# A change to a kernel

A Trainium2 kernel in raw Bass. Each change is traced through the code before it is run; then its result is given, and at the end why.

## The inputs

From the reference program:

~~~python
kernel_name = 'mk_flamingo_gated_d1_seqx_r4_269d28'
~~~

The reference program's inputs, by name, type and shape:

~~~text
x: float32 [4, 512, 512]
ctx_1024: float32 [4, 512, 256]
g_xattn: float32 [1]
g_ffn: float32 [1]
L0_xattn_Wq: float32 [512, 512]
L0_xattn_bq: float32 [512]
L0_xattn_Wk: float32 [256, 512]
L0_xattn_bk: float32 [512]
L0_xattn_Wv: float32 [256, 512]
L0_xattn_bv: float32 [512]
L0_xattn_Wkv_dca: float32 [256, 1024]
L0_xattn_bkv_dca: float32 [1024]
L0_xattn_qn_w: float32 [32]
L0_xattn_qn_b: float32 [32]
L0_xattn_kn_w: float32 [32]
L0_xattn_kn_b: float32 [32]
L0_xattn_kn_dca_w: float32 [32]
L0_xattn_kn_dca_b: float32 [32]
L0_xattn_Wo: float32 [512, 512]
L0_xattn_bo: float32 [512]
L0_ffn_gate_W_packed: int32 [4096, 256]
L0_ffn_gate_scales: float32 [4096, 16]
L0_ffn_up_W_packed: int32 [4096, 256]
L0_ffn_up_scales: float32 [4096, 16]
L0_ffn_down_W_packed: int32 [512, 2048]
L0_ffn_down_scales: float32 [512, 128]
~~~

## The kernel

This version passes the check below. Parts that the changes do not touch are left out, as marked.

~~~python
from contextlib import ExitStack
import concourse.bass as bass
from concourse import mybir
F32 = mybir.dt.float32
F16 = mybir.dt.float16
BF16 = mybir.dt.bfloat16
I32 = mybir.dt.int32
U32 = mybir.dt.uint32
U16 = mybir.dt.uint16
U8 = mybir.dt.uint8
ALU = mybir.AluOpType
ACT = mybir.ActivationFunctionType
AX = mybir.AxisListType
P = 128
B, S, D = 4, 512, 512
H, HD = 16, 32
KD, DCA = 256, 16
SM = S - DCA
F = 4096
TT = S // P
KT = D // P
YT = KD // P
NC = F // P
LASTM = SM - (TT - 1) * P
VW = 3 * HD + 1
QW = 3 * HD
KW = QW + 2
EPS_X, EPS_H = 1e-5, 1e-6
SCALE = HD ** -0.5
WS = 4
R = 2
GU = 2 * 2 * KT * P
WCH = GU + 2 * D
GR = NC * 16 // P
SG = 2 * GR + TT
UG, UD = NC, NC // 2
POW2 = 0x7F800000
TINY = 2.0 ** -40
W_UP = 2.0 ** 10
# ... lines 40 to 45 stand in the diff
TP_M = TP_K + H
TP_C = TP_M + H
TP_L = TP_C + TT
TP_N = TP_L + 2 * TT
SA_Q = 0
SA_KV = SA_Q + TT
SA_A = SA_KV + 2 * TT
SA_O = SA_A + TT * H
SA_U = SA_O + TT
SA_N = SA_U + NC
SB_B = 0
SB_G = TT * H
SB_N = SB_G + NC
def block_kernel(nc, x, ctx, g_xattn, g_ffn, Wq, bq, Wk, bk, Wv, bv, Wkv_dca, bkv_dca, qn_w, qn_b,
                 kn_w, kn_b, knd_w, knd_b, Wo, bo, gW, gS, uW, uS, dW, dS, out):
    wscratch = nc.dram_tensor("wscratch", [NC, P, WCH], F16, kind="Internal").ap()
    with ExitStack() as stack:
        def sb(name, shape, dt):
            return stack.enter_context(nc.sbuf_tensor(name, shape, dt))
        def psum(name, shape, dt):
            return stack.enter_context(nc.psum_tensor(name, shape, dt))
        def sem(name):
            return stack.enter_context(nc.semaphore(name))
# ... lines 69 to 71 left out
        wq = sb("wq", [P, KT, D], F32)
        wkv = sb("wkv", [P, YT, 2 * D], F32)
        wdca = sb("wdca", [P, YT, 2 * D], F32)
        wo = sb("wo", [P, KT, D], F32)
        bq_b = sb("bq_b", [P, D], F32)
        bkv_b = sb("bkv_b", [P, 2, 2 * D], F32)
        bo_b = sb("bo_b", [P, D], F32)
# ... lines 79 to 83 left out
        kmask = sb("kmask", [P, 2, 2], F32)
        mhalf = sb("mhalf", [P, TT * H], F32)
        qk_p2 = sb("qk_p2", [P, 4], F32)
        exp_scale = sb("exp_scale", [P, 1], F32)
        dg = sb("dg", [P, NC], F32)
        mu = sb("mu", [P, NC], F32)
        out_scale = sb("out_scale", [P, 1], F32)
        scales = sb("scales", [P, SG * P], F32)
# ... lines 92 to 97 left out
        x_sb = sb("x_sb", [P, TT, D], F32)
        xn = sb("xn", [P, TT, D], F32)
        bst = sb("bst", [P, TT, 6], F32)
        mv = sb("mv", [P, TT, 2], F32)
        rstd = sb("rstd", [P, TT], F32)
        y_sb = sb("y_sb", [P, TT, KD], F32)
# ... lines 104 to 113 stand in the diff
        vv = sb("vv", [P, TT, H, VW], BF16)
# ... lines 115 to 121 stand in the diff
        gl = sb("gl", [P, R, S], F32)
        it = sb("it", [P, R, S], F32)
        ihl = sb("ihl", [P, R, 2, S], F16)
        xhl = sb("xhl", [P, R, 2, D], F16)
        ost = sb("ost", [P, R, D], F32)
        qT, kT = qkT[:, 0, :, :], qkT[:, 1, :, :]
        wst = qkT[:, :, :, :].rearrange("p a h t -> p (a h t)")[:, 0:WS * WCH].rearrange("p (s n) -> p s n", s=WS)
        xT = xnT[:, :, :].rearrange("p k t -> p (k t)").bitcast(F16).rearrange("p (l k t) -> p l k t", l=2, k=KT)
        cen = phl[:, :, :, :, :].rearrange("p r l k t -> p (r l k t)").bitcast(F32).rearrange(
            "p (a t d) -> p a t d", a=2, t=TT)
        codes = phl[:, 0, :, :, :].rearrange("p l k t -> p (l k t)").bitcast(I32).rearrange(
            "p (s k c) -> p s k c", s=4, k=4)
        codesb = phl[:, 1, 0, 0:2, :].bitcast(BF16)
        codes16 = phl[:, 1, 0, 2:4, :].bitcast(U16)
# ... lines 136 to 147 stand in the diff
        ringO = psum("ringO", [P, R, 512], F32)
        ringT = psum("ringT", [P, R, 512], F32)
        ringT16 = ringT[:, :, :].bitcast(F16)
        ringOb = ringO[:, :, :].bitcast(BF16)
# ... lines 152 to 161 left out
        s_stc = sem("s_stc")
        s_ct = sem("s_ct")
        s_c16 = sem("s_c16")
        s_ss = sem("s_ss")
# ... lines 166 to 171 stand in the diff
        s_xn = sem("s_xn")
# ... lines 173 to 180 stand in the diff
        s_pl = sem("s_pl")
        s_pv = sem("s_pv")
        s_of = sem("s_of")
        s_ctx = sem("s_ctx")
        s_l2 = sem("s_l2")
        s_load = [sem(f"s_load{i}") for i in range(WS)]
        s_wused = sem("s_wused")
# ... lines 188 to 190 left out
        s_ost = sem("s_ost")
        s_out = [sem(f"s_out{i}") for i in range(R)]
# ... lines 193 to 196 left out
        def acc(tt):
            return ringO[:, tt, :] if tt < R else ringT[:, tt - R, :]
# ... lines 199 to 232 left out
        def _(sp):
            for n in range(R):
                sp.sem_inc(s_wst[n], 16)
                sp.sem_inc(s_out[n], 16)
# ... lines 237 to 239 left out
            sp.dma_start(sd[:, :, :], dS.rearrange("(t p) k -> p t k", p=P)).then_inc(s_scales, 16)
# ... lines 241 to 243 left out
            def codes_gu(j, r, slot):
                sp.dma_start(codes[:, slot, 0:2, :].rearrange("p k c -> p (k c)"), gWv[j, r]).then_inc(s_code[slot], 16)
                sp.dma_start(codes[:, slot, 2:4, :].rearrange("p k c -> p (k c)"), uWv[j, r]).then_inc(s_code[slot], 16)
            def codes_d(j, slot):
                sp.dma_start(codes[:, slot, 0:2, :], dWv[j][:, 0:2]).then_inc(s_code[slot], 16)
                sp.dma_start(codes[:, slot, 2:4, :], dWv[j][:, 2:4]).then_inc(s_code[slot], 16)
            for n in range(4):
# ... lines 251 to 256 stand in the diff
                sp.wait_ge(s_wf, u + (1 + R))
                sp.dma_start(wscratch[c][:, 0:GU], whl[:, n % R, :]).then_inc(s_wst[n % R], 16)
            with sp.Fori(0, UG // 4 - 1) as q:
                for n in range(4):
                    sp.wait_ge(s_cb, 4 * q + (n + 1))
                    codes_gu(2 * q + (2 + n // 2), n % 2, n)
                    store_gu(4 * q + n, 4 * q + n, n)
            for n in range(4):
                sp.wait_ge(s_cb, UG - 4 + n + 1)
                codes_d(n, n)
                store_gu(UG - 4 + n, UG - 4 + n, n)
            def store_d(j, u, n):
                sp.wait_ge(s_wf, u + (1 + R))
                for r in range(2):
                    sp.dma_start(wscratch[2 * j + r][:, GU:WCH], whl[:, n % R, r * 2 * D:(r + 1) * 2 * D]).then_inc(
                        s_wst[n % R], 16)
            with sp.Fori(0, UD // 4 - 1) as q:
                for n in range(4):
                    sp.wait_ge(s_cb, 4 * q + (UG + n + 1))
# ... lines 276 to 279 left out
            for n in range(R):
                sp.wait_ge(s_wst[n], 16 + 16 * UG // R + 32 * UD // R)
            def batch(b, last):
                heads = sp.snap(b * H + (H + R)) if not last else B * H + R
                with sp.Fori(0, NC // WS) as q:
                    for n in range(WS):
# ... lines 286 to 297 stand in the diff
            for n in range(R):
                sp.wait_ge(s_out[n], 16 + 16 * B * TT // R)
        @block.gpsimd
        def _(pool):
# ... lines 302 to 304 left out
            pool.memset(kmask[:, :, :], 0.0)
# ... lines 306 to 314 left out
            pool.affine_select(out=kmask[:, 1, 1:2], in_=kmask[:, 1, 1:2], compare_op=ALU.is_gt, fill=1.0,
# ... lines 316 to 318 left out
            pool.affine_select(out=spread, in_=spread, compare_op=ALU.is_ge, fill=0.0,
                               base=0, pattern=[[P, 16], [1, P]], channel_multiplier=-16)
            pool.drain()
            pool.affine_select(out=spread, in_=spread, compare_op=ALU.is_ge, fill=0.0,
# ... lines 323 to 329 stand in the diff
            def inverse_root(v, n, count):
# ... lines 331 to 346 stand in the diff
                        pool.tensor_tensor(ihl[:, n, 1, :], it[:, n, :], ihl[:, n, 0, :], ALU.subtract).then_inc(s_il, 1)
        @block.scalar
        def _(act):
            act.sem_inc(tp_free, R)
            act.sem_inc(sb_free, R)
            act.sem_inc(s_c16, R)
            act.sem_inc(s_ss, R)
            def cast_codes(q, n):
                act.wait_ge(s_code[n], q * 32 + 32)
                act.wait_ge(s_ct, q * 4 + (n + 1))
                act.activation(codesb[:, n % R, :],
                               codes[:, n, :, :].rearrange("p k c -> p (k c)").bitcast(U8)[:, 0:4 * 512:4],
                               ACT.Copy).then_inc(s_cb, 1)
            def codes_out(u, n):
                act.wait_ge(s_ct, u + (1 + R))
                act.wait_ge(s_wf, u + 1)
                act.activation(codes16[:, n % R, :], ringOb[:, n % R, 0:512], ACT.Copy).then_inc(s_c16, 1)
                act.activation(ssb[:, n % R, :, :, :].rearrange("p k l c -> p (k l c)"),
                               spread_ring(n).rearrange("p a b -> p (a b)"), ACT.Copy).then_inc(s_ss, 1)
            for i in range(3):
                act.wait_ge(s_st, i + 1)
                act.activation(sT[:, 4 * i:4 * i + 4, :, :].rearrange("p g l c -> p (g l c)"), turn_bank(i),
                               ACT.Copy).then_inc(s_stc, 1)
# ... lines 370 to 384 left out
            with act.Fori(0, B) as b:
                def tp_wait(i):
                    act.wait_ge(tp_full, b * TP_N + (i + 1))
                for tt in range(TT):
                    tp_wait(TP_X + tt)
                    act.activation(xnT[:, :, tt * P:(tt + 1) * P],
                                   ringT[:, tt % R, :].rearrange("p (k t) -> p k t", k=KT), ACT.Copy).then_inc(tp_free, 1)
                for tt in range(TT):
                    tp_wait(TP_Y + tt)
                    src = ringT[:, tt % R, 0:YT * P].rearrange("p (k t) -> p k t", k=YT)
                    if tt < TT - 1:
                        i = act.activation(yT[:, :, tt * P:(tt + 1) * P], src, ACT.Copy)
                    else:
# ... lines 398 to 431 stand in the diff
                                   ringT[:, tt % R, :].rearrange("p (k t) -> p k t", k=KT), ACT.Copy).then_inc(tp_free, 1)
                for tt in range(TT):
                    for l in range(2):
                        tp_wait(TP_L + 2 * tt + l)
                        act.activation(xT[:, l, :, tt * P:(tt + 1) * P],
                                       ringT16[:, l, 0:512].rearrange("p (k t) -> p k t", k=KT), ACT.Copy).then_inc(tp_free, 1)
                with act.Fori(0, NC // 2) as q:
                    for n in range(2):
                        act.wait_ge(sb_full, b * SB_N + q * 2 + (SB_G + n + 1))
                        act.wait_ge(sa_free, b * SA_N + q * 2 + (SA_U + n + 1))
                        act.activation(gl[:, n, :], ringB[:, n, :], ACT.Gelu_apprx_tanh,
                                       scale=dg[:, bass.ds(q * 2 + n, 1)]).then_inc(sb_free, 1)
                        act.wait_ge(sa_free, b * SA_N + q * 2 + (SA_U + n + 1 + R))
                        act.wait_ge(s_wused, b * NC + q * 2 + (n + 1 + WS - R))
                        act.activation(ihl[:, n, 0, :], it[:, n, :], ACT.Copy).then_inc(s_ih, 1)
        @block.tensor
        def _(pe):
            pe.sem_inc(s_ct, R)
            pe.sem_inc(s_pv, R)
            pe.sem_inc(s_wused, WS)
# ... lines 452 to 483 left out
            def batch(b):
                def tp_wait(i):
                    pe.wait_ge(tp_free, b * TP_N + (i + 1))
                def sa_wait(i):
                    pe.wait_ge(sa_free, b * SA_N + (i + 1))
                pe.wait_ge(s_ost, b * TT + 1)
                for tt in range(TT):
                    tp_wait(TP_X + tt)
                    pe.wait_ge(s_xn, b * TT + (tt + 1))
                    for k in range(KT):
                        i = pe.transpose(ringT[:, tt % R, k * P:(k + 1) * P], xn[:, tt, k * P:(k + 1) * P], ident[:, :])
                    i.then_inc(tp_full, 1)
                pe.wait_ge(s_y, b * 16 + 16)
                for tt in range(TT):
                    tp_wait(TP_Y + tt)
                    for k in range(YT):
                        i = pe.transpose(ringT[:, tt % R, k * P:(k + 1) * P], y_sb[:, tt, k * P:(k + 1) * P], ident[:, :])
                    i.then_inc(tp_full, 1)
                for tt in range(TT):
                    sa_wait(SA_Q + tt)
                    tp_wait(TP_X + tt + R)
                    for k in range(KT):
# ... lines 506 to 512 stand in the diff
                        last = tt == TT - 1
                        for k in range(YT):
                            i = pe.matmul(ringA[:, e, :], yT[:, k, tt * P:(tt + 1) * P], wkv[:, k, e * D:(e + 1) * D],
                                          start=(k == 0), stop=(k == YT - 1 and not last))
                        if last:
                            for k in range(YT):
                                w = wdca[:, k, :].rearrange("p (a h d) -> p h a d", a=2, h=H)
# ... lines 520 to 535 stand in the diff
                        pe.matmul(ringA[:, tt % R, :], qT[0:QW, bass.ds(h, 1), tt * P:(tt + 1) * P].rearrange("p a t -> p (a t)"),
                                  kT[0:QW, bass.ds(h, 1), :].rearrange("p a t -> p (a t)"),
                                  start=True, stop=True).then_inc(sa_full, 1)
                def turn_max(h, n):
                    pe.wait_ge(s_mneg, b * H + h + 1)
                    pe.wait_ge(tp_free, b * TP_N + h + (TP_M + 1))
                    for tt in range(TT):
                        i = pe.transpose(ringT16[QW:KW, n, tt * P:(tt + 1) * P], mneg[:, n, tt, :], ident16[:, :])
                    i.then_inc(tp_full, 1)
                def scores(h):
                    pe.wait_ge(tp_free, b * TP_N + h + (TP_M + 1 + R))
                    for k in range(TT):
                        pe.wait_ge(sb_free, b * SB_N + h * TT + (k + 1))
                        pe.matmul(ringB[:, k % R, :], kT[0:KW, bass.ds(h, 1), k * P:(k + 1) * P].rearrange("p a t -> p (a t)"),
# ... lines 550 to 556 stand in the diff
                            for l in range(2):
                                pe.matmul(ringO[:, 0, tt * VW:(tt + 1) * VW], phl[:, n, l, k, tt * P:(tt + 1) * P],
                                          vv[:, k, bass.ds(h, 1), :].rearrange("p a w -> p (a w)"),
                                          start=(k == 0 and l == 0), stop=(k == TT - 1 and l == 1))
                        for l in range(2):
                            i = pe.matmul(ringO[:, 1, tt * VW:(tt + 1) * VW], phl[:, n, l, TT - 1, tt * P:(tt + 1) * P],
                                          vd[:, bass.ds(h, 1), :].rearrange("p a w -> p (a w)"),
                                          start=(l == 0), stop=(l == 1))
                    i.then_inc(s_pv, 1)
                pe.wait_ge(tp_free, b * TP_N + (TP_M + R))
# ... lines 567 to 583 left out
                for tt in range(TT):
# ... lines 585 to 587 left out
                    i.then_inc(tp_full, 1)
                for tt in range(TT):
# ... lines 590 to 594 left out
                    i.then_inc(sa_full, 1)
                for tt in range(TT):
                    pe.wait_ge(s_l2, b * TT + (tt + 1))
                    for l in range(2):
                        tp_wait(TP_L + 2 * tt + l)
# ... lines 600 to 602 left out
                        i.then_inc(tp_full, 1)
                def gate_up(q, c, n):
                    w = wst[:, n % WS, 0:GU].rearrange("p (l m k c) -> p l m k c", l=2, m=2, k=KT)
                    pe.wait_ge(s_load[n % WS], b * (16 * NC // WS) + q * 16 + 16)
                    for m in range(2):
                        if m == 0:
                            pe.wait_ge(sb_free, b * SB_N + c + (SB_G + 1))
                            dst = ringB[:, n % R, :]
                        else:
                            pe.wait_ge(sa_free, b * SA_N + c + (SA_U + 1))
# ... lines 613 to 617 left out
                        i.then_inc(sb_full if m == 0 else sa_full, 1)
# ... lines 619 to 626 left out
                pe.wait_ge(tp_free, b * TP_N + (TP_N + R))
# ... lines 628 to 638 left out
                pe.sem_inc(s_dn, 1)
            with pe.Fori(0, B) as b:
                batch(b)
        @block.vector
        def _(dve):
# ... lines 644 to 650 stand in the diff
            dve.tensor_reduce(stat[:, 1:2], sd[:, :, :].rearrange("p t k -> p (t k)"), AX.X, ALU.max,
                              apply_absolute_value=True)
            dve.drain()
            dve.tensor_scalar(pgu[:, :, :], pgu[:, :, :], TINY, None, ALU.max)
# ... lines 655 to 658 left out
            dve.tensor_tensor(mprod[:, :], pgu[:, 0, :], pgu[:, 1, :], ALU.mult)
# ... lines 660 to 666 left out
            dve.tensor_tensor(sgu[:, :, :, :].rearrange("p m c k -> p (m c) k"), sgu[:, :, :, :].rearrange("p m c k -> p (m c) k"),
                              igu[:, :, :].rearrange("p m c -> p (m c)").unsqueeze(2).broadcast_to([P, 2 * NC, 16]),
                              ALU.mult).then_inc(s_stat, 1)
# ... lines 670 to 674 left out
            dve.reciprocal(stat[:, 4:6], stat[:, 2:4])
            dve.tensor_tensor(out_scale[:, :], stat[:, 2:3], stat[:, 3:4], ALU.mult)
            dve.drain()
# ... lines 678 to 691 stand in the diff
            dve.sem_inc(s_shl, 1)
            def weights(u, n, stores, down):
                dve.drain()
# ... lines 695 to 712 left out
                for l in range(2):
# ... lines 714 to 717 left out
                    i = dve.tensor_tensor(w, v, ssb[:, n % R, :, l, :].unsqueeze(2).broadcast_to([P, 4, 2, P]), ALU.mult)
                i.then_inc(s_wf, 1)
            done = 16 + 16 * UG // R
            with dve.Fori(0, UG // 4) as q:
                for n in range(4):
                    weights(4 * q + n, n, q * 32 + (16 + 16 * (n // R)), None)
            with dve.Fori(0, UD // 4) as q:
# ... lines 725 to 730 stand in the diff
                              apply_absolute_value=True)
            dve.drain()
            dve.tensor_scalar(qk_p2[:, 0:2], qk_p2[:, 0:2], TINY, None, ALU.max)
# ... lines 734 to 737 left out
            dve.scalar_tensor_tensor(exp_scale[:, :], qk_p2[:, 0:1], SCALE, qk_p2[:, 1:2], ALU.mult, ALU.mult)
            dve.drain()
            dve.tensor_scalar(qwb[:, :, :], qwb[:, :, :], qk_p2[:, 2:3], None, ALU.mult)
            dve.tensor_scalar(kwb[:, :, :, :].rearrange("p a b d -> p (a b d)"),
                              kwb[:, :, :, :].rearrange("p a b d -> p (a b d)"), qk_p2[:, 3:4], None, ALU.mult)
            for tt in range(TT):
                kind = tt // (TT - 1)
                dve.tensor_copy(cat[:, tt, :, QW:KW], kmask[:, kind, :].unsqueeze(1).broadcast_to([P, H, 2]))
                dve.tensor_copy(vv[:, tt, :, VW - 1:VW], kmask[:, kind, 0:1].unsqueeze(1).broadcast_to([P, H, 1]))
            dve.tensor_copy(vd[:, :, VW - 1:VW], kmask[:, 1, 1:2].unsqueeze(1).broadcast_to([P, H, 1]))
            dve.wait_ge(s_tanh, 1)
# ... lines 749 to 790 stand in the diff
                    dve.tensor_tensor(src, src, dst[:, :, 0:HD], ALU.subtract)
                    dve.drain()
# ... lines 793 to 836 stand in the diff
                        dve.wait_ge(sa_full, b * SA_N + h * TT + (SA_A + tt + 1))
                        dve.tensor_reduce(pmx[:, tt, :], ringA[:, tt % R, :].rearrange("p (g k) -> p g k", k=DCA),
                                          AX.X, ALU.max).then_inc(sa_free, 1)
                    dve.drain()
# ... lines 841 to 851 stand in the diff
                    o = ringO[:, :, 0:TT * VW].rearrange("p a (t w) -> p a t w", t=TT)
                    for a in range(2):
                        dve.tensor_reduce(osum[:, a, :, :], o[:, a, :, 0:3 * HD].rearrange("p t (w d) -> p t d w", w=3),
                                          AX.X, ALU.add)
                    dve.reciprocal(orec[:, :, :], o[:, :, :, VW - 1]).then_inc(s_of, 1)
                    dve.drain()
                    dve.tensor_tensor(osum[:, :, :, :].rearrange("p a t d -> p (a t) d"),
                                      osum[:, :, :, :].rearrange("p a t d -> p (a t) d"),
                                      orec[:, :, :].rearrange("p a t -> p (a t)").unsqueeze(2).broadcast_to([P, 2 * TT, HD]),
                                      ALU.mult)
                    dve.drain()
                    dve.tensor_tensor(xn[:, :, bass.ds(h * HD, HD)], osum[:, 0, :, :], osum[:, 1, :, :],
# ... lines 864 to 896 stand in the diff
                        dve.wait_ge(sb_free, b * SB_N + q * 2 + (SB_G + n + 1 + R))
# ... lines 898 to 908 stand in the diff
        'gate_W_packed', 'gate_scales', 'up_W_packed', 'up_scales', 'down_W_packed', 'down_scales')]
_OUTS = [((B, S, D), 'float32')]
def kernel(**inputs):
# ... lines 912 to 927 left out
~~~

## The check

Each version is built for the chip and then run in the instruction-level simulator with its race detector on. The run must end, and the outputs must be finite and agree with the reference within bounds. A version can fail by a data race, a semaphore race, a deadlock, NaN or inf, wrong values, a read of memory that it has not written, or a refusal by the build. The simulator fills memory that was never written with NaN and refuses most reads of bytes that still belong to an earlier tile.

## Change 1, to the kernel above

~~~diff
--- before.py
+++ after.py
@@ -40,6 +40,9 @@
 X_UP = 2.0 ** 8
 I_UP = 2.0 ** -10
 CODE = 2.0 ** 14
+PR = TT
+NV = 3 + TT
+OST = (0, 2, 3, 1)
 TP_X, TP_Y = 0, TT
 TP_Q = TP_Y + TT
 TP_K = TP_Q + H
@@ -104,10 +107,10 @@
         yT = sb("yT", [P, YT, S], F32)
         yTd = sb("yTd", [P, YT, P], F32)
         xnT = sb("xnT", [P, KT, S], F32)
-        t0 = sb("t0", [P, 2 * D], F32)
-        t1 = sb("t1", [P, D], F32)
-        t2 = sb("t2", [P, D], F32)
-        hsum = sb("hsum", [P, H], F32)
+        val = sb("val", [P, D], F32)
+        vald = sb("vald", [P, D], F32)
+        sq = sb("sq", [P, R, D], F32)
+        hsum = sb("hsum", [P, KT * H], F32)
         hrs = sb("hrs", [P, 2, TT, H], F32)
         cat = sb("cat", [P, TT, H, KW], F16)
         qkT = sb("qkT", [P, 2, H, S], F16)
@@ -115,7 +118,7 @@
         vd = sb("vd", [P, H, VW], BF16)
         pmx = sb("pmx", [P, TT, S // DCA], F32)
         mneg = sb("mneg", [P, R, TT, 2], F16)
-        pf = sb("pf", [P, R, S], F32)
+        pf = sb("pf", [P, PR, S], F32)
         phl = sb("phl", [P, R, 2, TT, S], F16)
         osum = sb("osum", [P, 2, TT, HD], F32)
         orec = sb("orec", [P, 2, TT], F32)
@@ -136,12 +139,11 @@
         nib = phl[:, 1, 1, 0:2, :].bitcast(U16)
         nibs = phl[:, 1, 1, 2:4, :].bitcast(U16)
         val16 = phl[:, 1, 1, 2:4, :]
-        ssb = pf[:, :, :].rearrange("p s n -> p (s n)").bitcast(F16).rearrange("p (s k l c) -> p s k l c", s=R, k=4, l=2)
+        ssb = pf[:, 0:R, :].rearrange("p s n -> p (s n)").bitcast(F16).rearrange("p (s k l c) -> p s k l c", s=R, k=4, l=2)
         free16 = qkT[:, :, :, :].rearrange("p a h t -> p (a h t)")
         spread = free16[:, 0:16 * P].rearrange("p (j c) -> p j c", j=16)
         shl = free16[:, 16 * P:16 * P + 2 * SG * P].rearrange("p (l n) -> p l n", l=2)
         sT = free16[:, 16 * P + 2 * SG * P:16 * P + 4 * SG * P].rearrange("p (g l c) -> p g l c", g=SG, l=2)
-        wf = xn[:, :, :].rearrange("p a b -> p (a b)")
         whl = xnT[:, :, :].rearrange("p k t -> p (k t)").bitcast(F16).rearrange("p (s n) -> p s n", s=R)
         ringA = psum("ringA", [P, R, 512], F32)
         ringB = psum("ringB", [P, R, 512], F32)
@@ -166,6 +168,7 @@
         s_wf = sem("s_wf")
         s_wst = [sem(f"s_wst{i}") for i in range(R)]
         s_x = sem("s_x")
+        s_xl = sem("s_xl")
         s_y = sem("s_y")
         s_var = sem("s_var")
         s_rstd = sem("s_rstd")
@@ -173,8 +176,11 @@
         tp_full, tp_free = sem("tp_full"), sem("tp_free")
         sa_full, sa_free = sem("sa_full"), sem("sa_free")
         sb_full, sb_free = sem("sb_full"), sem("sb_free")
+        s_cen = sem("s_cen")
+        s_sq = sem("s_sq")
         s_hn = sem("s_hn")
         s_cat = sem("s_cat")
+        s_hl = sem("s_hl")
         s_v = sem("s_v")
         s_mneg = sem("s_mneg")
         s_ph = sem("s_ph")
@@ -251,6 +257,7 @@
                 codes_gu(n // 2, n % 2, n)
             for dst, src in params:
                 sp.dma_start(dst, src).then_inc(s_par, 16)
+            sp.dma_start(xn[:, :, :], x[0].rearrange("(t p) d -> p t d", p=P)).then_inc(s_xl, 16)
             sp.dma_start(x_sb[:, :, :], x[0].rearrange("(t p) d -> p t d", p=P)).then_inc(s_x, 16)
             sp.dma_start(y_sb[:, :, :], ctx[0].rearrange("(t p) d -> p t d", p=P)).then_inc(s_y, 16)
             def store_gu(c, u, n):
@@ -286,12 +293,14 @@
                         sp.wait_ge(s_wused, b * NC + q * WS + (n + 1))
                         sp.wait_ge(s_pv, heads)
                         sp.dma_start(wst[:, n, :], wscratch[q * WS + n]).then_inc(s_load[n], 16)
-                for tt in range(TT):
-                    sp.wait_ge(s_ost, b * TT + (tt + 2))
-                    sp.dma_start(out[b, tt * P:(tt + 1) * P, :], ost[:, tt % R, :]).then_inc(s_out[tt % R], 16)
+                if not last:
+                    sp.dma_start(xn[:, :, :], x[b + 1].rearrange("(t p) d -> p t d", p=P)).then_inc(s_xl, 16)
+                    sp.dma_start(y_sb[:, :, :], ctx[b + 1].rearrange("(t p) d -> p t d", p=P)).then_inc(s_y, 16)
+                for i, tt in enumerate(OST):
+                    sp.wait_ge(s_ost, b * TT + (i + R + 1))
+                    sp.dma_start(out[b, tt * P:(tt + 1) * P, :], ost[:, i % R, :]).then_inc(s_out[i % R], 16)
                 if not last:
                     sp.dma_start(x_sb[:, :, :], x[b + 1].rearrange("(t p) d -> p t d", p=P)).then_inc(s_x, 16)
-                    sp.dma_start(y_sb[:, :, :], ctx[b + 1].rearrange("(t p) d -> p t d", p=P)).then_inc(s_y, 16)
             with sp.Fori(0, B - 1) as b:
                 batch(b, False)
             batch(B - 1, True)
@@ -323,7 +332,6 @@
                                base=15, pattern=[[-P, 16], [-1, P]], channel_multiplier=16)
             pool.drain()
             pool.memset(stat[:, 6:8], 0.0).then_inc(s_init, 1)
-            pool.sem_inc(s_pl, R)
             pool.sem_inc(s_il, R)
             pool.wait_ge(s_stat, 1)
             pool.partition_all_reduce(stat[:, 2:4], stat[:, 0:2], P, bass.bass_isa.ReduceOp.max).then_inc(s_allmax, 1)
@@ -331,16 +339,11 @@
                 pool.wait_ge(s_var, count)
                 pool.tensor_tensor(v, v, mhalf[:, 0:n], ALU.pow).then_inc(s_rstd, 1)
             with pool.Fori(0, B) as b:
-                inverse_root(rstd[:, :], TT, b * 4 + 1)
+                inverse_root(rstd[:, :], TT, b * NV + 1)
                 for a in range(2):
-                    inverse_root(hrs[:, a, :, :].rearrange("p t h -> p (t h)"), TT * H, b * 4 + (2 + a))
-                with pool.Fori(0, H // 2) as q:
-                    for n in range(2):
-                        for k in range(TT):
-                            pool.wait_ge(s_ph, b * (H * TT) + q * (2 * TT) + (n * TT + k + 1))
-                            pool.tensor_tensor(phl[:, n, 1, k, :], pf[:, k % R, :], phl[:, n, 0, k, :],
-                                               ALU.subtract).then_inc(s_pl, 1)
-                inverse_root(rstd[:, :], TT, b * 4 + 4)
+                    inverse_root(hrs[:, a, :, :].rearrange("p t h -> p (t h)"), TT * H, b * NV + (2 + a))
+                for tt in range(TT):
+                    inverse_root(rstd[:, tt:tt + 1], 1, b * NV + (4 + tt))
                 with pool.Fori(0, NC // 2) as q:
                     for n in range(2):
                         pool.wait_ge(s_ih, b * NC + 2 * q + (n + 1))
@@ -398,34 +401,52 @@
                         act.activation(yT[:, :, tt * P:SM], src[:, :, 0:LASTM], ACT.Copy)
                         i = act.activation(yTd[:, :, LASTM:P], src[:, :, LASTM:P], ACT.Copy)
                     i.then_inc(tp_free, 1)
-                for a, (tp, dup, rows) in enumerate(((TP_Q, 1, QW), (TP_K, 2, KW))):
+                def squares(i):
+                    act.wait_ge(s_cen, b * (2 * TT) + (i + 1))
+                    act.activation(sq[:, i % R, :], cen[:, i // TT, i % TT, :], ACT.Square).then_inc(s_sq, 1)
+                def high(a):
                     for tt in range(TT):
                         act.wait_ge(s_hn, b * (2 * TT) + (a * TT + tt + 1))
-                        act.activation(cat[:, tt, :, dup * HD:(dup + 1) * HD], cat[:, tt, :, 0:HD],
-                                       ACT.Copy).then_inc(s_cat, 1)
-                    with act.Fori(0, H // R) as q:
+                        c = cen[:, a, tt, :].rearrange("p (h d) -> p h d", h=H)
+                        hi = cat[:, tt, :, 0:QW].rearrange("p h (w d) -> p h w d", w=3)[:, :, 0:2 + a:1 + a, :]
+                        act.activation(hi, c.unsqueeze(2).broadcast_to([P, H, 2, HD]), ACT.Copy).then_inc(s_cat, 1)
+                def turned(a, start, heads):
+                    tp, rows = ((TP_Q, QW), (TP_K, KW))[a]
+                    with act.Fori(start // R, (start + heads) // R) as q:
                         for n in range(R):
                             act.wait_ge(tp_full, b * TP_N + R * q + (tp + n + 1))
                             act.activation(qkT[0:rows, a, bass.ds(R * q + n, 1), :].rearrange("p a t -> p (a t)"),
                                            ringT16[0:rows, n, 0:S], ACT.Copy).then_inc(tp_free, 1)
+                for i in range(TT + 1):
+                    squares(i)
+                high(0)
+                squares(TT + 1)
+                turned(0, 0, H // 2)
+                squares(TT + 2)
+                turned(0, H // 2, H // 2)
+                squares(TT + 3)
+                high(1)
+                turned(1, 0, H)
                 def maxima(h, n):
                     act.wait_ge(tp_full, b * TP_N + h + (TP_M + 1))
                     act.activation(qT[QW:KW, bass.ds(h, 1), :].rearrange("p a t -> p (a t)"),
                                    ringT16[QW:KW, n, 0:S], ACT.Copy).then_inc(tp_free, 1)
-                def exps(h):
+                def exps(h, n):
+                    act.wait_ge(s_pv, b * H + h + 1)
                     for k in range(TT):
                         act.wait_ge(sb_full, b * SB_N + h * TT + (k + 1))
-                        act.wait_ge(s_pl, b * (H * TT) + h * TT + (k + 1))
-                        act.activation(pf[:, k % R, :], ringB[:, k % R, :], ACT.Exp,
-                                       scale=exp_scale[:, 0:1]).then_inc(sb_free, 1)
+                        if k % 2 == 0:
+                            act.wait_ge(s_pl, b * (H * 2) + h * 2 + (k // 2 + 1))
+                        act.activation(pf[:, k, :], ringB[:, k % R, :], ACT.Exp, scale=exp_scale[:, 0:1]).then_inc(sb_free, 1)
+                        act.activation(phl[:, n, 0, k, :], pf[:, k, :], ACT.Copy).then_inc(s_ph, 1)
                 maxima(0, 0)
-                exps(0)
+                exps(0, 0)
                 maxima(1, 1)
                 with act.Fori(0, (H - 2) // 2) as q:
                     for n in range(2):
-                        exps(2 * q + (n + 1))
+                        exps(2 * q + (n + 1), 1 - n)
                         maxima(2 * q + (n + 2), n)
-                exps(H - 1)
+                exps(H - 1, 1)
                 for tt in range(TT):
                     tp_wait(TP_C + tt)
                     act.activation(xnT[:, :, tt * P:(tt + 1) * P],
@@ -506,7 +527,7 @@
                         i = pe.matmul(ringA[:, tt % R, :], xnT[:, k, tt * P:(tt + 1) * P], wq[:, k, :],
                                       start=(k == 0), stop=(k == KT - 1))
                     i.then_inc(sa_full, 1)
-                for tt in range(TT):
+                def keys_values(tt):
                     tp_wait(TP_Y + tt + R)
                     for e in range(2):
                         sa_wait(SA_KV + 2 * tt + e)
@@ -520,16 +541,24 @@
                                 i = pe.matmul(ringA[:, e, :], yTd[:, k, :], w[:, e * (H // 2):(e + 1) * (H // 2)],
                                               start=False, stop=(k == YT - 1))
                         i.then_inc(sa_full, 1)
-                for a, (tp, rows) in enumerate(((TP_Q, QW), (TP_K, KW))):
-                    with pe.Fori(0, H // R) as q:
+                def turn_qk(a, start, heads):
+                    tp, rows = ((TP_Q, QW), (TP_K, KW))[a]
+                    with pe.Fori(start // R, (start + heads) // R) as q:
                         for n in range(R):
-                            pe.wait_ge(s_cat, b * (2 * TT) + (a + 1) * TT)
+                            pe.wait_ge(s_hl, b * (2 * TT) + (a + 1) * TT)
                             pe.wait_ge(tp_free, b * TP_N + R * q + (tp + n + 1))
                             for tt in range(TT):
                                 i = pe.transpose(ringT16[0:rows, n, tt * P:(tt + 1) * P],
                                                  cat[:, tt, bass.ds(R * q + n, 1), 0:rows].rearrange("p a w -> p (a w)"),
                                                  ident16[:, :])
                             i.then_inc(tp_full, 1)
+                keys_values(0)
+                keys_values(1)
+                turn_qk(0, 0, H // 2)
+                keys_values(2)
+                turn_qk(0, H // 2, H // 2)
+                keys_values(3)
+                turn_qk(1, 0, H)
                 def scores_max(h):
                     for tt in range(TT):
                         pe.wait_ge(sa_free, b * SA_N + h * TT + (SA_A + tt + 1))
@@ -550,7 +579,7 @@
                                   qT[0:KW, bass.ds(h, 1), :].rearrange("p a t -> p (a t)"),
                                   start=True, stop=True).then_inc(sb_full, 1)
                 def weigh(h, n):
-                    pe.wait_ge(s_pl, b * (H * TT) + h * TT + (TT + R))
+                    pe.wait_ge(s_pl, b * (H * 2) + h * 2 + (2 + PR // 2))
                     pe.wait_ge(s_of, b * H + h + 1)
                     for tt in range(TT):
                         for k in range(TT):
@@ -644,7 +673,8 @@
             dve.sem_inc(sa_free, R)
             dve.sem_inc(s_wf, R)
             dve.sem_inc(s_of, 1)
-            dve.sem_inc(s_ost, 1)
+            dve.sem_inc(s_ost, R)
+            dve.sem_inc(s_pl, PR // 2)
             dve.wait_ge(s_scales, 48)
             dve.wait_ge(s_init, 1)
             dve.tensor_reduce(pgu[:, :, :], sgu[:, :, :, :], AX.X, ALU.max, apply_absolute_value=True)
@@ -678,14 +708,15 @@
             dve.tensor_scalar(mprod[:, :], mprod[:, :], stat[:, 4:5], None, ALU.mult)
             dve.tensor_scalar(sd[:, :, :], sd[:, :, :], stat[:, 5:6], W_UP, ALU.mult, ALU.mult)
             dve.drain()
-            big, dif = wf[:, 0:SG * P], t0[:, 0:SG * P // 2]
+            big = gl[:, :, :].rearrange("p a b -> p (a b)")[:, 0:SG * P // 2]
+            dif = sq[:, :, :].rearrange("p a b -> p (a b)")[:, 0:SG * P // 2]
             for h in range(2):
                 half = slice(h * SG * P // 2, (h + 1) * SG * P // 2)
-                dve.tensor_scalar(big[:, half], scales[:, half], 2.0 ** 15 + 1.0, None, ALU.mult)
-                dve.drain()
-                dve.tensor_tensor(dif, big[:, half], scales[:, half], ALU.subtract)
-                dve.drain()
-                dve.tensor_tensor(shl[:, 0, half], big[:, half], dif, ALU.subtract)
+                dve.tensor_scalar(big, scales[:, half], 2.0 ** 15 + 1.0, None, ALU.mult)
+                dve.drain()
+                dve.tensor_tensor(dif, big, scales[:, half], ALU.subtract)
+                dve.drain()
+                dve.tensor_tensor(shl[:, 0, half], big, dif, ALU.subtract)
                 dve.drain()
                 dve.tensor_tensor(shl[:, 1, half], scales[:, half], shl[:, 0, half], ALU.subtract)
             dve.drain()
@@ -725,6 +756,19 @@
                 for n in range(4):
                     weights(4 * q + (UG + n), n, q * 64 + (done + 32 * (n // R)), 8 * q + 2 * n)
             dve.wait_ge(s_par, NPAR)
+            def center(v, n):
+                dve.tensor_reduce(hsum[:, 0:n], v, AX.X, ALU.add)
+                dve.drain()
+                dve.scalar_tensor_tensor(v, hsum[:, 0:n].unsqueeze(2).broadcast_to([P, n, HD]), -1.0 / HD, v,
+                                         ALU.mult, ALU.add)
+                dve.drain()
+            center(wq[:, :, :].rearrange("p k (h d) -> p (k h) d", h=H), KT * H)
+            center(bq_b[:, :].rearrange("p (h d) -> p h d", h=H), H)
+            for k in range(YT):
+                center(wkv[:, k, :].rearrange("p (h w) -> p h w", h=H)[:, :, 0:HD], H)
+                center(wdca[:, k, 0:D].rearrange("p (h d) -> p h d", h=H), H)
+            for kind in range(2):
+                center(bkv_b[:, kind, :].rearrange("p (h w) -> p h w", h=H)[:, :, 0:HD], H)
             dve.tensor_reduce(qk_p2[:, 0:1], qwb[:, :, :].rearrange("p a d -> p (a d)"), AX.X, ALU.max,
                               apply_absolute_value=True)
             dve.tensor_reduce(qk_p2[:, 1:2], kall[:, :, :].rearrange("p a d -> p (a d)"), AX.X, ALU.max,
@@ -749,42 +793,29 @@
             dve.tensor_scalar(bo_b[:, :], bo_b[:, :], tgates[:, 0:1], None, ALU.mult)
             dve.tensor_scalar(out_scale[:, :], out_scale[:, :], tgates[:, 1:2], None, ALU.mult)
             dve.drain()
-            with dve.Fori(0, B) as b:
-                def layer_norm(roots, up, tile):
-                    for tt in range(TT):
-                        dve.bn_stats(bst[:, tt, :], x_sb[:, tt, :])
-                    dve.drain()
-                    for tt in range(TT):
-                        dve.bn_aggr(mv[:, tt, :], bst[:, tt, :])
-                    dve.drain()
-                    dve.tensor_scalar(rstd[:, :], mv[:, :, 1], up ** -2, EPS_X * up ** -2, ALU.mult,
-                                      ALU.add).then_inc(s_var, 1)
-                    dve.wait_ge(s_rstd, b * 4 + roots)
-                    for tt in range(TT):
-                        i = dve.tensor_scalar(xn[:, tt, :], x_sb[:, tt, :], mv[:, tt, 0:1], rstd[:, tt:tt + 1],
-                                              ALU.subtract, ALU.mult)
-                        tile(tt, i)
-                dve.wait_ge(s_x, b * 16 + 16)
-                layer_norm(1, 1.0, lambda tt, i: i.then_inc(s_xn, 1))
-                def head_stats(a, tt, src):
-                    dve.drain()
-                    dve.tensor_reduce(hsum[:, :], src, AX.X, ALU.add)
-                    dve.drain()
-                    c = cen[:, a, tt, :].rearrange("p (h d) -> p h d", h=H)
-                    dve.scalar_tensor_tensor(c, hsum[:, :].unsqueeze(2).broadcast_to([P, H, HD]), -1.0 / HD, src,
-                                             ALU.mult, ALU.add)
-                    dve.drain()
-                    dve.tensor_tensor(t2[:, :], cen[:, a, tt, :], cen[:, a, tt, :], ALU.mult)
-                    dve.drain()
-                    dve.tensor_reduce(hrs[:, a, tt, :], t2[:, :].rearrange("p (h d) -> p h d", h=H), AX.X, ALU.add)
+            def first_norm(b):
+                dve.wait_ge(s_xl, b * 16 + 16)
+                for tt in range(TT):
+                    dve.bn_stats(bst[:, tt, :], xn[:, tt, :])
+                dve.drain()
+                for tt in range(TT):
+                    dve.bn_aggr(mv[:, tt, :], bst[:, tt, :])
+                dve.drain()
+                dve.tensor_scalar(rstd[:, :], mv[:, :, 1], 1.0, EPS_X, ALU.mult, ALU.add).then_inc(s_var, 1)
+                dve.wait_ge(s_rstd, b * NV + 1)
+                for tt in range(TT):
+                    dve.tensor_scalar(xn[:, tt, :], xn[:, tt, :], mv[:, tt, 0:1], rstd[:, tt:tt + 1],
+                                      ALU.subtract, ALU.mult).then_inc(s_xn, 1)
+            first_norm(0)
+            def batch(b, last):
+                def head_sums(i):
+                    a, tt = i // TT, i % TT
+                    dve.wait_ge(s_sq, b * (2 * TT) + (i + 1))
+                    dve.tensor_reduce(hrs[:, a, tt, :], sq[:, i % R, :].rearrange("p (h d) -> p h d", h=H), AX.X, ALU.add)
                     if tt == TT - 1:
                         dve.drain()
                         dve.tensor_scalar(hrs[:, a, :, :], hrs[:, a, :, :], 1.0 / HD, EPS_H, ALU.mult,
                                           ALU.add).then_inc(s_var, 1)
-                for tt in range(TT):
-                    dve.wait_ge(sa_full, b * SA_N + (SA_Q + tt + 1))
-                    dve.tensor_tensor(t1[:, :], ringA[:, tt % R, :], bq_b[:, :], ALU.add).then_inc(sa_free, 1)
-                    head_stats(0, tt, t1[:, :].rearrange("p (h d) -> p h d", h=H))
                 def split_values(dst, src):
                     dve.tensor_copy(dst[:, :, 0:HD], src)
                     dve.drain()
@@ -793,44 +824,65 @@
                     dve.tensor_copy(dst[:, :, HD:2 * HD], src)
                     dve.drain()
                     return dve.tensor_tensor(dst[:, :, 2 * HD:3 * HD], src, dst[:, :, HD:2 * HD], ALU.subtract)
-                for tt in range(TT):
+                def keys_values(tt):
                     kind = tt // (TT - 1)
+                    dve.drain()
                     for e in range(2):
                         dve.wait_ge(sa_full, b * SA_N + (SA_KV + 2 * tt + e + 1))
-                        dve.tensor_tensor(t0[:, e * D:(e + 1) * D], ringA[:, e, :], bkv_b[:, kind, e * D:(e + 1) * D],
-                                          ALU.add).then_inc(sa_free, 1)
-                    kv = t0[:, :].rearrange("p (h w) -> p h w", h=H)
-                    head_stats(1, tt, kv[:, :, 0:HD])
-                    val = kv[:, :, HD:2 * HD]
+                        src = ringA[:, e, :].rearrange("p (h w) -> p h w", h=H // 2)
+                        bias = bkv_b[:, kind, e * D:(e + 1) * D].rearrange("p (h w) -> p h w", h=H // 2)
+                        half = slice(e * D // 2, (e + 1) * D // 2)
+                        i = dve.tensor_tensor(cen[:, 1, tt, half].rearrange("p (h d) -> p h d", d=HD), src[:, :, 0:HD],
+                                              bias[:, :, 0:HD], ALU.add)
+                        if e == 1:
+                            i.then_inc(s_cen, 1)
+                        dve.tensor_tensor(val[:, half].rearrange("p (h d) -> p h d", d=HD), src[:, :, HD:2 * HD],
+                                          bias[:, :, HD:2 * HD], ALU.add).then_inc(sa_free, 1)
+                    dve.drain()
+                    v = val[:, :].rearrange("p (h d) -> p h d", h=H)
                     if kind:
-                        v2 = t1[:, :].rearrange("p (h d) -> p h d", h=H)
-                        dve.tensor_scalar(v2, val, kmask[:, 1, 1:2], None, ALU.mult)
+                        v2 = vald[:, :].rearrange("p (h d) -> p h d", h=H)
+                        dve.tensor_scalar(v2, v, kmask[:, 1, 1:2], None, ALU.mult)
                         dve.drain()
-                        dve.tensor_scalar(val, val, kmask[:, 1, 0:1], None, ALU.mult)
+                        dve.tensor_scalar(v, v, kmask[:, 1, 0:1], None, ALU.mult)
+                        dve.drain()
                         split_values(vd, v2)
-                    i = split_values(vv[:, tt, :, :], val)
+                    i = split_values(vv[:, tt, :, :], v)
                     if kind:
                         i.then_inc(s_v, 1)
-                    dve.drain()
-                for a, wb in ((0, None), (1, None)):
-                    dve.wait_ge(s_rstd, b * 4 + (2 + a))
-                    if a:
-                        dve.wait_ge(tp_full, b * TP_N + TP_K)
+                    head_sums(TT + tt)
+                def low(a, tt):
+                    c = cen[:, a, tt, :].rearrange("p (h d) -> p h d", h=H)
+                    lo = 2 - a
+                    dve.wait_ge(s_cat, b * (2 * TT) + (a * TT + tt + 1))
+                    dve.tensor_tensor(cat[:, tt, :, lo * HD:(lo + 1) * HD], c, cat[:, tt, :, 0:HD],
+                                      ALU.subtract).then_inc(s_hl, 1)
+                def norm(a):
+                    dve.wait_ge(s_rstd, b * NV + (2 + a))
                     for tt in range(TT):
                         w = qwb if a == 0 else kwb[:, tt // (TT - 1), :, :]
                         c = cen[:, a, tt, :].rearrange("p (h d) -> p h d", h=H)
-                        lo = 2 if a == 0 else 1
                         dve.tensor_tensor(c, c, hrs[:, a, tt, :].unsqueeze(2).broadcast_to([P, H, HD]), ALU.mult)
                         dve.drain()
                         dve.tensor_tensor(c, c, w[:, 0, :].unsqueeze(1).broadcast_to([P, H, HD]), ALU.mult)
                         dve.drain()
-                        dve.tensor_tensor(c, c, w[:, 1, :].unsqueeze(1).broadcast_to([P, H, HD]), ALU.add)
-                        dve.drain()
-                        dve.tensor_copy(cat[:, tt, :, 0:HD], c)
-                        dve.drain()
-                        dve.tensor_tensor(cat[:, tt, :, lo * HD:(lo + 1) * HD], c, cat[:, tt, :, 0:HD],
-                                          ALU.subtract).then_inc(s_hn, 1)
-                dve.drain()
+                        dve.tensor_tensor(c, c, w[:, 1, :].unsqueeze(1).broadcast_to([P, H, HD]), ALU.add).then_inc(s_hn, 1)
+                        if tt:
+                            low(a, tt - 1)
+                    low(a, TT - 1)
+                for tt in range(TT):
+                    dve.wait_ge(sa_full, b * SA_N + (SA_Q + tt + 1))
+                    dve.tensor_tensor(cen[:, 0, tt, :], ringA[:, tt % R, :], bq_b[:, :], ALU.add).then_inc(sa_free, 1)
+                    dve.drain()
+                    dve.sem_inc(s_cen, 1)
+                    if tt:
+                        head_sums(tt - 1)
+                head_sums(TT - 1)
+                keys_values(0)
+                norm(0)
+                for tt in range(1, TT):
+                    keys_values(tt)
+                norm(1)
                 def maxima(h, n):
                     dve.drain()
                     for tt in range(TT):
@@ -841,11 +893,11 @@
                     dve.wait_ge(tp_full, b * TP_N + h + (TP_M - 1))
                     dve.tensor_reduce(mneg[:, n, :, 0], pmx[:, :, 0:SM // DCA], AX.X, ALU.max, negate=True)
                     dve.tensor_scalar(mneg[:, n, :, 1], pmx[:, :, SM // DCA], -1.0, None, ALU.mult).then_inc(s_mneg, 1)
-                def high(h, n):
-                    dve.wait_ge(s_pv, b * H + h + 1)
-                    for k in range(TT):
-                        dve.wait_ge(sb_free, b * SB_N + h * TT + (k + 1 + R))
-                        dve.tensor_copy(phl[:, n, 0, k, :], pf[:, k % R, :]).then_inc(s_ph, 1)
+                def lows(h, n):
+                    for j in range(TT // 2):
+                        dve.wait_ge(s_ph, b * (H * TT) + h * TT + (2 * j + 2))
+                        dve.tensor_tensor(phl[:, n, 1, 2 * j:2 * j + 2, :], pf[:, 2 * j:2 * j + 2, :],
+                                          phl[:, n, 0, 2 * j:2 * j + 2, :], ALU.subtract).then_inc(s_pl, 1)
                 def head_out(h, n):
                     dve.drain()
                     dve.wait_ge(s_pv, b * H + h + (1 + R))
@@ -864,33 +916,45 @@
                                       ALU.add).then_inc(s_ctx, 1)
                 maxima(0, 0)
                 maxima(1, 1)
-                high(0, 0)
+                lows(0, 0)
                 with dve.Fori(0, (H - 2) // 2) as q:
                     for n in range(2):
                         h = 2 * q + (n + 1)
                         maxima(h + 1, n)
-                        high(h, 1 - n)
+                        lows(h, 1 - n)
                         head_out(h - 1, n)
-                high(H - 1, 1)
+                lows(H - 1, 1)
                 head_out(H - 2, 0)
                 head_out(H - 1, 1)
-                for tt in range(TT):
+                dve.wait_ge(s_x, b * 16 + 16)
+                for tt in range(TT):
+                    dve.tensor_tensor(x_sb[:, tt, :], x_sb[:, tt, :], bo_b[:, :], ALU.add)
+                def split(tt):
+                    dve.wait_ge(s_rstd, b * NV + (4 + tt))
+                    dve.tensor_scalar(xn[:, tt, :], x_sb[:, tt, :], mv[:, tt, 0:1], rstd[:, tt:tt + 1],
+                                      ALU.subtract, ALU.mult)
+                    dve.drain()
+                    if tt >= R:
+                        dve.wait_ge(tp_full, b * TP_N + (TP_L + 2 * (tt - R) + 2))
+                    dve.tensor_copy(xhl[:, tt % R, 0, :], xn[:, tt, :])
+                    dve.drain()
+                    dve.tensor_tensor(xhl[:, tt % R, 1, :], xn[:, tt, :], xhl[:, tt % R, 0, :],
+                                      ALU.subtract).then_inc(s_l2, 1)
+                for tt in range(TT):
+                    dve.drain()
                     dve.wait_ge(sa_full, b * SA_N + (SA_O + tt + 1))
                     dve.scalar_tensor_tensor(x_sb[:, tt, :], ringA[:, tt % R, :], tgates[:, 0:1], x_sb[:, tt, :],
                                              ALU.mult, ALU.add).then_inc(sa_free, 1)
-                dve.drain()
-                for tt in range(TT):
-                    dve.tensor_tensor(x_sb[:, tt, :], x_sb[:, tt, :], bo_b[:, :], ALU.add)
-                dve.drain()
-                def split(tt, i):
-                    dve.drain()
-                    if tt >= R:
-                        dve.wait_ge(tp_full, b * TP_N + (TP_L + 2 * (tt - R) + 2))
-                    dve.tensor_copy(xhl[:, tt % R, 0, :], xn[:, tt, :])
-                    dve.drain()
-                    dve.tensor_tensor(xhl[:, tt % R, 1, :], xn[:, tt, :], xhl[:, tt % R, 0, :],
-                                      ALU.subtract).then_inc(s_l2, 1)
-                layer_norm(4, X_UP, split)
+                    dve.drain()
+                    dve.bn_stats(bst[:, tt, :], x_sb[:, tt, :])
+                    dve.drain()
+                    dve.bn_aggr(mv[:, tt, :], bst[:, tt, :])
+                    dve.drain()
+                    dve.tensor_scalar(rstd[:, tt:tt + 1], mv[:, tt, 1:2], X_UP ** -2, EPS_X * X_UP ** -2, ALU.mult,
+                                      ALU.add).then_inc(s_var, 1)
+                    if tt:
+                        split(tt - 1)
+                split(TT - 1)
                 with dve.Fori(0, NC // 2) as q:
                     for n in range(2):
                         dve.wait_ge(sa_full, b * SA_N + q * 2 + (SA_U + n + 1))
@@ -898,11 +962,16 @@
                         dve.wait_ge(s_il, b * NC + q * 2 + (n + 1))
                         dve.scalar_tensor_tensor(it[:, n, :], ringA[:, n, :], mu[:, bass.ds(q * 2 + n, 1)], gl[:, n, :],
                                                  ALU.mult, ALU.mult).then_inc(sa_free, 1)
+                if not last:
+                    first_norm(b + 1)
                 dve.wait_ge(s_dn, b + 1)
-                for tt in range(TT):
-                    dve.wait_ge(s_out[tt % R], b * (16 * TT // R) + (16 + 16 * (tt // R)))
-                    dve.scalar_tensor_tensor(ost[:, tt % R, :], acc(tt), out_scale[:, 0:1], x_sb[:, tt, :],
+                for i, tt in enumerate(OST):
+                    dve.wait_ge(s_out[i % R], b * (16 * TT // R) + (16 + 16 * (i // R)))
+                    dve.scalar_tensor_tensor(ost[:, i % R, :], acc(tt), out_scale[:, 0:1], x_sb[:, tt, :],
                                              ALU.mult, ALU.add).then_inc(s_ost, 1)
+            with dve.Fori(0, B - 1) as b:
+                batch(b, False)
+            batch(B - 1, True)
 _INS = ['x', 'ctx_1024', 'g_xattn', 'g_ffn'] + ['L0_xattn_' + n for n in (
     'Wq', 'bq', 'Wk', 'bk', 'Wv', 'bv', 'Wkv_dca', 'bkv_dca', 'qn_w', 'qn_b', 'kn_w', 'kn_b', 'kn_dca_w', 'kn_dca_b',
     'Wo', 'bo')] + ['L0_ffn_' + n for n in (
~~~

### Trace

1. The diff, in order.
 - Constants: PR=4, NV=7, OST=(0,2,3,1).
 - SBUF: `t0`, `t1`, `t2` become `val`, `vald`, `sq`; `hsum` grows; `pf` goes from 2 to 4 slots. `wf` is removed and `ssb` is a view of `pf[:, 0:R]`.
 - Semaphores: `s_xl`, `s_cen`, `s_sq`, `s_hl` are added.
 - SP: x is loaded into `xn` as well; `xn` and `y_sb` are loaded before the out stores, which follow OST.
 - Pool: the low-half subtraction goes; the last roots are taken per tile.
 - ACT: `squares`, `high`, split `turned` loops, and `exps`, which now also writes `phl` high.
 - PE: keys/values interleaved with `turn_qk`; new `s_pl` threshold.
 - DVE: `center`, `first_norm`, `head_sums`, `keys_values`, `low`, `norm`, `lows`, per-tile second norm, peeled last batch.

2. Space. The t-buffers were 4096+2048+2048 bytes; `val`+`vald`+`sq` are 2048+2048+4096. `pf` grows by 4096 and `hsum` by 192. The printed large buffers come to roughly 202,000 bytes, against about 208 KiB (212,992) usable. Allocations on omitted lines (such as `ident`) prevent an exact total. No overflow can be shown. `big` and `dif` need 12*128/2 = 768 floats; `gl` and `sq` hold 1024 each.

3. Load of `xn`. Does it overwrite a live `xn`? The last weight load of the batch waits `s_wused >= b*32+32`. With 4 preset, PE has then used 28 chunks of this batch. PE got there only after all four `s_l2` increments, which follow the last `split` read of `xn`. Those waits order the DMA. `y_sb` was read earlier still. `x_sb` is reloaded after `s_ost >= 4b+6`, which is 2 preset plus all four tiles.

4. `s_ost` preset 2, with PE still waiting `b * TT + 1`. For b=1 that is 5, so three tiles of batch 0 are out: 0, 2 and 3. Those are `ringO[0]`, `ringT[0]` and `ringT[1]`. The unread one is `ringO[1]`. PE begins with `ringT` and reaches `ringO` only in `weigh`, behind `s_pl` increments that DVE makes after its last `ost` instruction. The banks differ until then.

5. Counts of `s_var` and `s_rstd`: 1 + 2 + 4 = 7 = NV per batch, in the same order on DVE and Pool. For b=0 the thresholds are 1, 2, 3, then 4 to 7; `first_norm(1)` waits 8. Single `rstd` columns are disjoint between Pool's tile tt-1 and DVE's tile tt.

6. `sq` ring: `squares(i)` has no wait naming the reader. For i=2, `s_cen` >= 3 comes from `dve.sem_inc(s_cen, 1)` after a drain that follows `head_sums(0)`. For i=4 the increment sits in `keys_values(0)`, after its leading drain and after `head_sums(2)`. For i=7, `head_sums(5)` precedes the drain of `keys_values(3)`. The slot is read out each time.

7. Could the interleaving deadlock? ACT does squares 0 to 4, then `high(0)`. DVE's `head_sums(4)` needs only `squares(4)`, then `norm(0)` gives `s_hn`, ACT gives `s_cat`, and `low` gives `s_hl` up to 4. PE issues kv 0 and 1 first, then waits for `s_hl` 4. Square 5 needs kv 1; square 6 comes after the first eight turns, where PE also puts kv 2; square 7 matches kv 3. No cycle appears.

8. `cat` is shared by queries and keys. `high(1)` comes after `turned(0, 8, 8)`, whose `tp_full` waits cover every query transpose; this replaces the removed DVE wait on TP_K. For a=1 the slice `0:3:2` picks w=0 and 2, and `low` fills w=1; for a=0, w=0,1 and 2.

9. For `wq`, `center` uses view [P,64,32] with 64 sums. Centering weights and biases yields centered heads, so the numbers agree. PE reads `wq` only after `s_xn`, which follows the drains.

10. `phl` and `pf` across engines. For h=1, k=0, ACT waits `s_pl >= 3`: two preset plus `lows(0)` j=0, which frees pf slots 0 and 1. For h=2, `s_pv >= 3` means head 0 has been weighed, freeing n=0. The last head is 15 with n=1. `lows` waits `h*4+2j+2` on `s_ph`, and 16*4=64 per batch agrees. `weigh(0)` waits for 4, both low pairs. `cen`, an alias of `phl`, is dead by then: `maxima(0, 0)` depends on `s_mneg`, after DVE's last `low`.

11. `exps` inside ACT itself. It writes `act.activation(pf[:, k, :], ringB[:, k % R, :], ACT.Exp, ...).then_inc(sb_free, 1)` and the very next ACT instruction is `act.activation(phl[:, n, 0, k, :], pf[:, k, :], ACT.Copy)`. Is there an order from the write of `pf[:, k, :]` to that read? The `s_pv` wait is before the loop; the `sb_full` and `s_pl` waits precede the Exp. `sb_free` is raised by the Exp, but ACT does not wait on it. No `act.drain()` stands between.

12. Does queue order suffice? ScalarE's queue is strict FIFO, which gives issue order. The Trainium skill's VectorE page states that a same-engine read after write with nothing between was measured stale, and names a ScalarE accumulator output used by the next op as the same case. An elementwise ScalarE copy after an activation is not itself measured there. The removed code put this copy on DVE behind `dve.wait_ge(sb_free, ...)`; that wait has no successor. Every printed dependent DVE pair, new ones included, has a drain or a semaphore trip, such as `low` through `s_hn` and `s_cat`. This pair alone has neither, at k=0 of head 0 and at every later trip.

13. Remaining places. `split(0)` now runs before the later output projections are consumed, and `xT` aliases `xnT`. PE issues all four projections before the TP_L transposes and matmuls complete in program order, so ACT's `xT` writes come after. `split` writes `xn` after `sa_full` at SA_O, beyond the ctx transposes. Out stores: `s_out` thresholds follow i, two per slot.

14. Weighing. Semaphore totals, ring reuse and engine order close. What remains is the ACT read of `pf[:, k, :]` straight after its ACT write, with the former wait removed. It occurs on every schedule at the first head. If the detector accepts back-to-back ScalarE dependence in queue order, the version would pass; on the printed lines nothing orders the pair, so a data race is the forecast.

Verdict before the run: it fails with a data race (chance of passing: 40 in 100).

### Result

The version failed with a data race.

~~~text
RaceCondition: Single-core race (core 0)
READ(pf) without proper synchronization with prior op WRITE(pf) which is Activation instruction #207, but this READ is only synchronized with Activation instructions through #206.
Prior Instruction I-954 : ACT Activation wait:S[s_pl]>=R[Activation_tmp_951] out=[dt.float32@pf_set:[[2048, 128], [1, 512]]] in=[dt.float32@ringB_set:[[1024, 128], [1, 512]], 0, dt.float32@exp_scale_set:[[1, 128], [1, 1]], 0] func=ActivationFunctionType.Exp  update:S[sb_free]++1
[cut]
~~~

## Trying a fix

Steps 11, 12 and 14 found this fault. The unordered WRITE(pf) is ACT instruction #207, I-954, the `ACT.Exp` in `exps`; synchronization reaches only #206. The reader's line is cut, but the adjacent `phl` copy fits. An `act.drain()` between them supplies the missing completion order.

~~~diff
--- before.py
+++ after.py
@@ -439,4 +439,5 @@
                             act.wait_ge(s_pl, b * (H * 2) + h * 2 + (k // 2 + 1))
                         act.activation(pf[:, k, :], ringB[:, k % R, :], ACT.Exp, scale=exp_scale[:, 0:1]).then_inc(sb_free, 1)
+                        act.drain()
                         act.activation(phl[:, n, 0, k, :], pf[:, k, :], ACT.Copy).then_inc(s_ph, 1)
                 maxima(0, 0)
~~~

The drain completes each Exp before the copy reads its slot, for every head and tile. It changes no count and no space, and it waits on no other engine, so it adds no deadlock. Reuse of `pf` and `phl` stays behind `s_pl` and `s_pv`. The first run stopped early enough to hide a later fault, in the second norm, the preloads or the peeled batch, but the printed waits there close. Chance of passing: 80 in 100.

The patched version passed the check.

The run confirms that a completion order between the Exp and the `phl` copy clears the reported race in the simulator, and that no second fault fails the check; the patched version was not run on a chip. The drain cures the fault. It keeps every part of the change. The printed lines show no other place with the same slip.

## Why change 1 failed

For the race detector, queue order on ScalarE does not order a read after a write between two `activation` instructions; that rule comes from the message. Before the change the copy ran on DVE behind `dve.wait_ge(sb_free, b * SB_N + h * TT + (k + 1 + R))`, which waited for the Exp.

The Trainium skill's VectorE page measured such stale reads for VectorE pairs and for a ScalarE accumulator output used as a scale. A full-tile ScalarE copy is not measured there, so harm on a chip is unclear.

The trace in hindsight. The forecast was right, and step 11 decided it. The counts hold on recounting: 7 roots per batch, 768 floats, `s_ph` 64 per batch, `s_pl` 3 for h=1 and 4 for `weigh(0)`, `s_ost` 5 for b=1.

The open doubt of steps 12 and 14, whether the detector accepts a back-to-back ScalarE dependence, is settled: it does not. The places closed in steps 3 to 10 and 13 stand unchanged in the patched version, and the pass supports them in the simulator only. Step 2 rested partly on omitted allocations; step 3 on `s_wused` increments that are not printed.

To carry over. When a change moves a consumer onto the engine that produces its input, list the cross-engine wait it used to have and look for a drain or a completion wait that replaces it. ScalarE's FIFO issue order was not accepted as one here.
